# A change to a kernel

A Trainium2 kernel in raw Bass. Each change is traced through the code before it is run; then its result is given, and at the end why.

## The inputs

From the reference program:

~~~python
kernel_name = 'mk_hybrid_d1_jaxref_r8_f8b460'
~~~

The reference program's inputs, by name, type and shape:

~~~text
L0_attn_a_x: float32 [4, 1024, 128]
L0_attn_a_Wqkv: float32 [128, 384]
L0_attn_a_bqkv: float32 [384]
L0_attn_a_Wout: float32 [128, 128]
L0_attn_a_bout: float32 [128]
L0_attn_b_W_qkv: float32 [128, 384]
L0_attn_b_b_qkv: float32 [384]
L0_attn_b_W_out: float32 [128, 128]
L0_attn_b_b_out: float32 [128]
L0_ffn_w_gate: int32 [384, 128]
L0_ffn_w_up: int32 [384, 128]
L0_ffn_w_down: int32 [128, 384]
~~~

## The kernel

This version passes the check below. Parts that the changes do not touch are left out, as marked.

~~~python
# ... lines 1 to 4 stand in the diff
from concourse.alu_op_type import AluOpType as ALU
# ... lines 6 to 11 stand in the diff
B, S, E, H = 4, 1024, 128, 16
HD = E // H
HIDDEN = 384
FB = HIDDEN // P
EPS = 1e-5
DEQUANT = 1.0 / 127.0
# ... lines 18 to 24 stand in the diff
CHUNKS = B * S // CHUNK
KB = S // P
# ... lines 27 to 36 stand in the diff
BUFS = 3
RING = 3
PROBS = 6
SLOT_WEIGHTS = (1, 1, 1, 0)
SEM_DMA = 16
class Plan:
    def __init__(self, causal, turn, cut, idle_steps, lead, project_at):
# ... lines 44 to 46 left out
        for f in range(2):
            for j in ([0, 3, 2, 1] if causal and f == 0 else range(KB)):
                c0 = max(0, j * P - f * CHUNK) if causal else 0
                if c0 < CHUNK:
                    self.steps.append((f, j, c0))
# ... lines 52 to 55 left out
        for f in range(2):
            for qb in range(TPC):
                for c in range(HG):
                    width = (TPC * f + qb + 1) * P if causal else S
                    for kh in range(2):
                        w = min(width - kh * CHUNK, CHUNK)
                        if w > 0:
                            stream.append((f, c, qb, kh, w, causal and kh * CHUNK + w == width))
# ... lines 64 to 66 left out
        slots = [0 if i >= n - idle_steps else weight * (CHUNK - self.steps[s][2])
                 for i, (_, s) in enumerate(self.turn_steps) for weight in SLOT_WEIGHTS]
        total_c, total_s = sum(x[4] for _, x in jobs), sum(slots)
        placed, k, done_c, done_s = [], 0, 0, 0
        for w in slots:
            done_s += w
            slot = []
            while k < len(jobs) and (done_c + jobs[k][1][4] / 2) * total_s <= done_s * total_c:
                slot.append(jobs[k])
                done_c += jobs[k][1][4]
                k += 1
            placed.append(slot)
# ... lines 79 to 81 left out
        for i, (dw, s) in enumerate(self.turn_steps):
# ... lines 83 to 86 left out
            for jw, x in (y for slot in self.turn_jobs[i] for y in slot):
                if self.ends_half(x):
                    self.turn_ends[i + 1].append((jw, "shift", x[0]))
        units = [("exp", s, pair) for s in range(turn) for pair in range(2)]
        events, due, start = [], {}, None
        for k, x in enumerate(stream[:cut]):
            events.append(("job", x))
            if self.ends_half(x):
                due[k + 4] = ("shift", x[0])
# ... lines 96 to 100 left out
        self.before = events + units + list(due.values())
        self.project_at = project_at
        own = [i for i, (dw, _) in enumerate(self.turn_steps) if dw == 0]
        self.last_jobs = [[[x for x in slot if x[0] == 0] for slot in self.turn_jobs[i]] for i in own]
        self.last_ends = [[x for x in self.turn_ends[i] if x[0] == 0] for i in own]
        self.units_before = sum(kind != "job" for kind, *_ in self.before)
        self.units_turn = 2 * n + sum(map(len, self.turn_ends))
        self.units_all = (self.units_before + (WINDOWS - 1) * self.units_turn + 2 * len(own)
                          + sum(map(len, self.last_ends)) + 1)
        self.jobs_before, self.jobs_turn = cut, len(jobs)
        self.jobs_all = WINDOWS * len(stream)
        assert self.units_turn % 2 == 0
    def ends_half(self, job):
        f, c, qb, kh, _, _ = job
        return (c, qb, kh) == (HG - 1, TPC - 1, 0 if self.causal and f == 0 else 1)
PLANS = [Plan(causal=False, turn=3, cut=32 + 22, idle_steps=0, lead=7, project_at=(6, 8, 11)), Plan(causal=True, turn=2, cut=None, idle_steps=1, lead=12, project_at=(2, 4, 8))]
def transformer_pair_kernel(nc, x_in, wqkv_a, bqkv_a, wout_a, bout_a, wqkv_b, bqkv_b, wout_b, bout_b,
                            w_gate, w_up, w_down, out):
# ... lines 119 to 127 stand in the diff
        def sem(name):
            return ctx.enter_context(nc.semaphore(name))
        psum = ctx.enter_context(nc.psum_tensor("psum", [P, 8, CHUNK], F32))
        x = sb("x", [P, TILES, E], F32)
        first_stats = sb("first_stats", [P, TILES, 6], F32)
        first_moments = sb("first_moments", [P, 6, TILES], F32)
        stats = sb("stats", [P, 3, TPC, 6], F32)
        moments = sb("moments", [P, 3, 6, TPC], F32)
        power = sb("power", [P, TILES], F32)
        xn = sb("xn", [P, 2, TPC, E], F32)
        xt = sb("xt", [P, 2, CHUNK], F32)
# ... lines 139 to 157 stand in the diff
        att = sb("att", [P, WINDOWS, KB, HG * HD], F32)
        ot = sb("ot", [P, TPC, E], F32)
        ot_t = sb("ot_t", [P, CHUNK], F32)
        hid = sb("hid", [P, FB, CHUNK], F32)
        wqkv = sb("wqkv", [P, 2, 3, E], F32)
        wout = sb("wout", [P, 2, E], F32)
        bias_row = sb("bias_row", [1, 2, 4, E], F32)
# ... lines 165 to 167 left out
        wsize = 3 * FB * P
        wint = early[:, 0:wsize].bitcast(I32).rearrange("p (k c d) -> p k c d", k=3, c=FB)
        wflt = early[:, wsize:2 * wsize].rearrange("p (k c d) -> p k c d", k=3, c=FB)
        wqkv_raw = early[:, 2 * wsize:2 * wsize + 6 * E].rearrange("p (l n) -> p l n", l=2)
        bias_raw = early[0:1, 2 * wsize + 6 * E:2 * wsize + 12 * E].rearrange("p (l n) -> p l n", l=2)
        wffn = sb("wffn", [P, 3, FB, P], F32)
        ident = sb("ident", [P, P], F32)
# ... lines 175 to 181 stand in the diff
        zeroed = sem("zeroed")
        consts_ready = sem("consts_ready")
        v_set = sem("v_set")
        operands_zeroed = sem("operands_zeroed")
        ones_ready = sem("ones_ready")
        wqkv_ready = sem("wqkv_ready")
        wflt_ready = sem("wflt_ready")
        setup_psum = sem("setup_psum")
        setup_ready = sem("setup_ready")
        moment_steps = [sem(f"moment_steps{k}") for k in range(3)]
        var_ready = [sem(f"var_ready{k}") for k in range(3)]
        rstd_ready = [sem(f"rstd_ready{k}") for k in range(3)]
        xn_ready = [sem(f"xn_ready{k}") for k in range(2)]
        xt_psum = [sem(f"xt_psum{k}") for k in range(2)]
        xt_ready = [sem(f"xt_ready{k}") for k in range(2)]
# ... lines 197 to 205 stand in the diff
        vwin_ready = sem("vwin_ready")
        x_biased = sem("x_biased")
        ring_full = sem("ring_full")
        ring_free = sem("ring_free")
        begun = sem("begun")
        negmax_ready = sem("negmax_ready")
        shift_begun = sem("shift_begun")
        shift_ready = sem("shift_ready")
        shift_loaded = [sem(f"shift_loaded{f}") for f in range(2)]
        scores_ready = sem("scores_ready")
# ... lines 216 to 231 left out
        def wait(eng, s, value):
            if isinstance(value, int) and value <= 0:
                return
            eng.wait_ge(s, value)
        def windows(eng, body, turns):
            assert turns % BUFS == 0
            with eng.Fori(0, turns // BUFS) as i:
                for p in range(BUFS):
                    body(i * BUFS + p, p, i)
        def pipeline(eng, body, first=0):
            for n in range(first, 2):
                body(n, n % 2, n)
            with eng.Fori(1, CHUNKS // 2 - 1) as i:
                for p in range(2):
                    body(i * 2 + p, p, 2)
            for n in range(CHUNKS - 2, CHUNKS):
                body(n, n % 2, n)
# ... lines 249 to 252 left out
        def _(sp):
            def load_x(c, loaded):
                sp.dma_start(x[:, c * TPC:(c + 1) * TPC, :], x_tiles[:, c * TPC:(c + 1) * TPC, :]).then_inc(loaded, SEM_DMA)
            load_x(0, x_loaded[0])
            for l, (w, b, bo) in enumerate(((wqkv_a, bqkv_a, bout_a), (wqkv_b, bqkv_b, bout_b))):
                sp.dma_start(wqkv_raw[:, l, :], w).then_inc(qkv_weights_loaded, SEM_DMA)
                sp.dma_start(bias_raw[0:1, l, :], b.rearrange("(o n) -> o n", o=1)).then_inc(qkv_weights_loaded, SEM_DMA)
                sp.dma_start(bias_row[0:1, l, 3, :], bo.rearrange("(o n) -> o n", o=1)).then_inc(qkv_weights_loaded, SEM_DMA)
# ... lines 261 to 263 left out
            for k, w in enumerate((w_gate, w_up)):
                sp.dma_start(wint[:, k], w.rearrange("(c p) d -> p c d", p=P)).then_inc(other_weights_loaded, SEM_DMA)
            sp.dma_start(wint[:, 2], w_down.rearrange("d (c p) -> d c p", p=P)).then_inc(other_weights_loaded, SEM_DMA)
            for l, w in enumerate((wout_a, wout_b)):
                sp.dma_start(wout[:, l, :], w).then_inc(other_weights_loaded, SEM_DMA)
            def store_parts(layer, i, half):
                n = layer * CHUNKS + i * 2 + half
# ... lines 271 to 292 stand in the diff
                        store_parts(layer, i, half)
# ... lines 294 to 300 stand in the diff
                        store_parts(layer, i, half)
                for p in range(2):
                    sp.wait_ge(parts_stored[p], (layer + 1) * B * STORES)
                load_operands(1, 1)
# ... lines 305 to 311 stand in the diff
                    if kind != "job":
                        unit += 1
                def turn(w, buf, ends, load):
                    if load:
                        sp.wait_ge(sums_done, layer * WINDOWS * PLANS[0].n + w * plan.n + 1)
                        load_operands(w + 2, (buf + 2) % BUFS)
                    unit = unit_base + plan.units_before
                    for end in ends:
                        unit += 2
                        for dw, kind, f in end:
                            if kind == "shift":
                                shift_to_operand(f, (buf + dw) % BUFS, w * plan.units_turn + unit)
                            unit += 1
                windows(sp, lambda w, buf, lap: turn(w, buf, plan.turn_ends, True), WINDOWS - 1 - BUFS)
                for w in range(WINDOWS - 1 - BUFS, WINDOWS - 1):
                    turn(w, w % BUFS, plan.turn_ends, w + 2 < WINDOWS)
                turn(WINDOWS - 1, (WINDOWS - 1) % BUFS, plan.last_ends, False)
            for c in range(CHUNKS):
                sp.wait_ge(x_new, CHUNKS + c + 1)
                sp.dma_start(out_tiles[:, c * TPC:(c + 1) * TPC, :], x[:, c * TPC:(c + 1) * TPC, :]).then_inc(stored, SEM_DMA)
            sp.wait_ge(stored, CHUNKS * SEM_DMA)
        @block.gpsimd
        def _(pool):
            nc.gpsimd.memset(zeros[:], 0.0).then_inc(zeroed, 1)
# ... lines 336 to 369 stand in the diff
                half_base = layer * 2 * WINDOWS
                def copy_v(w, buf):
                    nc.gpsimd.tensor_copy(vwin[:, buf, :], v[:, bass.ds(w * VW, VW + VPAD)]).then_inc(vwin_ready, 1)
# ... lines 373 to 381 stand in the diff
                    if kind == "shift":
                        split_shift(0, what[0])
                pool.wait_ge(xn_ready[0], (layer + 1) * CHUNKS)
                nc.gpsimd.tensor_tensor(x[:], x[:], bvo[:, layer, 1:2, :].broadcast_to([P, TILES, E]), ALU.add).then_inc(x_biased, 1)
                def turn(w, buf, ends, copy):
                    if copy:
                        pool.wait_ge(sums_done, sums_base + w * plan.n + 1)
                        copy_v(w + 2, (buf + 2) % BUFS)
                    for end in ends:
                        for dw, kind, f in end:
                            if kind == "shift":
                                split_shift(w + dw, f)
                windows(pool, lambda w, buf, lap: turn(w, buf, plan.turn_ends, True), WINDOWS - 1 - BUFS)
                for w in range(WINDOWS - 1 - BUFS, WINDOWS - 1):
                    turn(w, w % BUFS, plan.turn_ends, w + 2 < WINDOWS)
                turn(WINDOWS - 1, (WINDOWS - 1) % BUFS, plan.last_ends, False)
                inverse_deviation(1, moments[:, 2], layer * CHUNKS + 1)
                def middle(n, buf, m):
                    out_stage, _, _, qkv_stage = stages(layer, m)
                    g = layer * CHUNKS + n
                    if qkv_stage:
# ... lines 403 to 416 stand in the diff
            def copy_xt(g, buf, bank):
                act.wait_ge(xt_psum[0], g + 1)
                wait(act, qkv_psum, 3 * (g - 1))
                nc.scalar.copy(xt[:, buf, :], psum[:, bank, :]).then_inc(xt_ready[0], 1)
            def take_qk(layer, g, buf, banks):
# ... lines 422 to 433 stand in the diff
                    copy_xt(n + 1, 1 - buf, 1 - buf)
                take_qk(0, n, buf, 2 + 3 * buf)
            pipeline(act, first_chunk)
            for layer, plan in enumerate(PLANS):
                unit_base = layer * PLANS[0].units_all
                sums_base = layer * WINDOWS * PLANS[0].n
                half_base = layer * 2 * WINDOWS
                def exp_unit(w, wmod, s, pair, unit, static_unit):
                    f, j, c0 = plan.steps[s]
                    bank = 2 * (static_unit % 2)
                    slot = (wmod * 2 * plan.n + 2 * s + pair) % PROBS
                    act.wait_ge(scores_ready, unit + 1)
                    if pair == 0:
# ... lines 447 to 449 left out
                    nc.scalar.activation(probs[:, slot, :, c0:], psum[:, bank:bank + 2, c0:], ACT.Exp,
                                         scale=SCORE_SCALE).then_inc(probs_ready, 1)
                def copy_sums(w, f):
                    act.wait_ge(sums_done, sums_base + w * plan.n + plan.half_end[f] + 1)
                    nc.scalar.copy(sums[:, f, :], psum[:, 7, :]).then_inc(sums_ready, 1)
                def copy_unit(w, kind, f, unit, static_unit):
                    bank = 2 * (static_unit % 2)
                    act.wait_ge(scores_ready, unit + 1)
                    if kind == "shift":
                        rows = SHIFT_PARTS * HG * TPC
                        nc.scalar.copy(shift_rows[:, f, :], psum[0:rows, bank, 0:P // 2].bitcast(BF16)).then_inc(probs_ready, 1)
                    else:
                        act.wait_ge(att_ready, half_base + 2 * w + f + 1)
                        src = psum[:, bank, :].rearrange("p (t h m) -> p t h m", t=TPC, h=HG)[:, :, :, 0:VH]
                        nc.scalar.copy(att_raw[:, f], src).then_inc(probs_ready, 1)
                def gather_heads(n, buf):
                    g = layer * CHUNKS + n
                    wait(act, ot_psum, g)
                    windows_of = bass.ds((n - buf) * (GROUPS // 2), GROUPS) if not isinstance(n, int) else \
                        slice(n // 2 * GROUPS, (n // 2 + 1) * GROUPS)
                    src = att[:, windows_of, TPC * buf:TPC * (buf + 1), :].rearrange("p g t e -> p t g e")
                    nc.scalar.copy(ot[:].rearrange("p t (g e) -> p t g e", g=GROUPS), src).then_inc(ot_ready, 1)
                def copy_ot(n, bank):
                    g = layer * CHUNKS + n
                    act.wait_ge(ot_psum, g + 1)
                    wait(act, oproj_psum, g)
                    nc.scalar.copy(ot_t[:], psum[:, bank, :]).then_inc(ot_t_ready, 1)
                def copy_ffn_xt(n, bank):
                    g = layer * CHUNKS + n
                    act.wait_ge(xt_psum[1], g + 1)
                    wait(act, gate_up_psum, 2 * FB * g)
                    nc.scalar.copy(ffn_xt[:], psum[:, bank, :]).then_inc(xt_ready[1], 1)
# ... lines 482 to 490 left out
                def turn(w, buf, steps, ends, unit, static_unit, between=None):
                    for i, ((dw, s), end) in enumerate(zip(steps, ends)):
                        for pair in range(2):
                            exp_unit(w + dw, (buf + dw) % BUFS, s, pair, unit + pair, static_unit + pair)
# ... lines 495 to 499 left out
                        for jw, kind, f in end:
                            copy_unit(w + jw, kind, f, unit, static_unit)
# ... lines 502 to 505 left out
                if layer == 0:
                    for k in range(3):
                        act.wait_ge(setup_psum, 2 + k)
                        nc.scalar.copy(wffn[:, k].rearrange("p c d -> p (c d)"), psum[:, k, 0:HIDDEN]).then_inc(setup_ready, 1)
                unit = unit_base
                for kind, *what in plan.before:
# ... lines 512 to 515 left out
                    if kind != "job":
                        unit += 1
                windows(act, lambda w, buf, lap: turn(w, buf, plan.turn_steps, plan.turn_ends, w * plan.units_turn + unit,
                                                 buf * plan.units_turn + unit), WINDOWS - 1)
                last, last_buf = WINDOWS - 1, (WINDOWS - 1) % BUFS
# ... lines 521 to 524 left out
                def silu(g, buf, c):
                    act.wait_ge(gate_up_psum, 2 * FB * g + 2 * c + 1)
                    if c == 0:
                        wait(act, down_psum, g)
                    nc.scalar.activation(hid[:, c, :], psum[:, 2 + 2 * (c % 2), :], ACT.Silu).then_inc(silu_ready, 1)
                def middle(n, buf, m):
                    out_stage, ffn_stage, _, qkv_stage = stages(layer, m)
                    g = layer * CHUNKS + n
                    if out_stage:
                        if m == 0:
                            act.wait_ge(att_ready, half_base + 2 * WINDOWS + 2)
# ... lines 536 to 542 left out
                    if qkv_stage:
# ... lines 544 to 547 left out
                pipeline(act, middle, -1)
        @block.vector
        def _(dve):
            dve.sem_inc(att_ready, 2)
            def row_moments(k, st, mo, first_tile, tiles, count):
                for t in range(tiles):
                    ins = nc.vector.bn_stats(st[:, t, :], x[:, bass.ds(first_tile + t, 1), :].rearrange("p o e -> p (o e)"))
                ins.then_inc(moment_steps[k], 1)
                s = st.rearrange("p t s -> p s t")
                dve.wait_ge(moment_steps[k], 3 * count + 1)
                nc.vector.tensor_tensor(mo[:, 2], s[:, 1], s[:, 4], ALU.add)
                nc.vector.tensor_tensor(mo[:, 3], s[:, 1], s[:, 4], ALU.subtract)
                nc.vector.tensor_tensor(mo[:, 4], s[:, 2], s[:, 5], ALU.add).then_inc(moment_steps[k], 1)
                dve.wait_ge(moment_steps[k], 3 * count + 2)
                nc.vector.tensor_scalar(mo[:, 0], mo[:, 2], 0.5, None, ALU.mult)
                nc.vector.tensor_scalar(mo[:, 4], mo[:, 4], 1.0 / E, EPS, ALU.mult, ALU.add)
# ... lines 564 to 566 left out
                nc.vector.tensor_tensor(mo[:, 5], mo[:, 3], mo[:, 4], ALU.add).then_inc(var_ready[k], 1)
            def normalise(k, n, mo, column, out, before):
                wait(dve, xt_psum[k], before)
                for t in range(TPC):
                    ins = nc.vector.tensor_scalar(out[:, t, :], x[:, bass.ds(n * TPC + t, 1), :].rearrange("p o e -> p (o e)"),
                                                  mo[:, 0, bass.ds(column + t, 1)], mo[:, 1, bass.ds(column + t, 1)],
                                                  ALU.subtract, ALU.mult)
                ins.then_inc(xn_ready[k], 1)
            def add_to_x(n, bank, done):
                tiles = bass.ds(n * TPC, TPC)
                nc.vector.tensor_tensor(x[:, tiles, :], psum[:, bank, :].rearrange("p (t e) -> p t e", e=E), x[:, tiles, :],
                                        ALU.add).then_inc(done, 1)
            def split_chunk(layer, n, buf, v_bank):
                g = layer * CHUNKS + n
                dve.wait_ge(qkv_psum, 3 * (g + 1))
                bv = bvo[:, layer, 0, :].rearrange("p (g c d) -> p g c d", g=GROUPS, d=HD)
                vb = v[:, bass.ds((n - buf) * (GROUPS * VW // 2), GROUPS * VW)].rearrange("p (g k c d) -> p g k c d", g=GROUPS, k=KB, d=VH)
                for t in range(TPC):
                    src = psum[:, v_bank, t * P:(t + 1) * P].rearrange("p (g c d) -> p g c d", g=GROUPS, d=HD)
# ... lines 586 to 596 stand in the diff
                                                src.rearrange("p (h t d) -> p t h d", t=3, d=HD))
                ins.then_inc(wqkv_ready, 1)
            def first_row_moments(n, chunks, count):
                tiles = slice(n * TPC, (n + chunks) * TPC)
                row_moments(2, first_stats[:, tiles], first_moments[:, :, tiles], n * TPC, chunks * TPC, count)
            dve.wait_ge(x_loaded[0], SEM_DMA)
            first_row_moments(0, 1, 0)
            dve.wait_ge(qkv_weights_loaded, 6 * SEM_DMA)
            order_columns(0)
            dve.wait_ge(rstd_ready[2], 1)
            normalise(0, 0, first_moments, 0, xn[:, 0], 0)
            order_columns(1)
            dve.wait_ge(x_loaded[1], SEM_DMA)
            first_row_moments(1, 1, 1)
            dve.wait_ge(rstd_ready[2], 2)
            normalise(0, 1, first_moments, TPC, xn[:, 1], 0)
            dve.wait_ge(x_loaded[2], (CHUNKS - 2) * SEM_DMA)
            first_row_moments(2, CHUNKS - 2, 2)
            dve.wait_ge(rstd_ready[2], 3)
# ... lines 616 to 621 left out
            pipeline(dve, first_chunk)
            dve.wait_ge(other_weights_loaded, 5 * SEM_DMA)
            nc.vector.tensor_scalar(wflt, wint, DEQUANT, None, ALU.mult).then_inc(wflt_ready, 1)
            for layer, plan in enumerate(PLANS):
                job_base = layer * PLANS[0].jobs_all
                unit_base = layer * PLANS[0].units_all
                half_base = layer * 2 * WINDOWS
                def run_job(job, index, static_index):
                    f, c, qb, kh, width, diagonal = job
                    slot = static_index % RING
                    src, dst = psum[:, 4 + slot, 0:width], maxima[:, f, c, qb, kh:kh + 1]
                    dve.wait_ge(ring_full, index + 1)
                    if diagonal:
                        dve.sem_inc(begun, 1)
                        nc.vector.tensor_tensor_reduce(out=junk[:, slot, 0:width], in0=src, in1=mask[:, CHUNK - width:], scale=1.0,
                                                       scalar=LOWEST, op0=ALU.add, op1=ALU.max, accum_out=dst).then_inc(ring_free, 1)
                    else:
                        nc.vector.tensor_reduce(dst, src, AX_X, ALU.max).then_inc(ring_free, 1)
                def negate_max(f, index):
                    dve.wait_ge(ring_free, index)
                    src = maxima[:, f, :, :, 0:1] if plan.causal and f == 0 else maxima[:, f]
                    nc.vector.tensor_reduce(negmax[:, f, :].rearrange("p (h t) -> p h t", h=HG), src, AX_X, ALU.max,
                                            negate=True).then_inc(negmax_ready, 1)
                def invert_denominators(w, f, unit):
                    dve.wait_ge(probs_ready, unit + 1)
                    nc.vector.reciprocal(rden[:, f], att_raw[:, f, :, :, HD]).then_inc(rden_ready, 1)
                def scale_sums(w, f):
                    dve.wait_ge(rden_ready, half_base + 2 * w + f + 1)
                    dst = att[:, bass.ds(w, 1), TPC * f:TPC * (f + 1), :].rearrange("p o t (h d) -> p (o t) h d", h=HG)
                    nc.vector.tensor_tensor(dst, att_raw[:, f, :, :, 0:HD],
                                            rden[:, f].rearrange("p t (h o) -> p t h o", o=1).broadcast_to([P, TPC, HG, HD]),
# ... lines 653 to 660 left out
                def normalise_rows(n):
                    g = layer * CHUNKS + n
                    dve.wait_ge(rstd_ready[1], g + 1)
# ... lines 664 to 723 left out
                def middle(n, buf, m):
                    out_stage, ffn_stage, residual_stage, qkv_stage = stages(layer, m)
# ... lines 726 to 733 left out
                    def gate(c):
                        dve.wait_ge(silu_ready, FB * (g + 1) + c + 1)
                        dve.wait_ge(gate_up_psum, 2 * FB * (g + 1) + 2 * c + 2)
                        nc.vector.tensor_tensor(hid[:, c, :], psum[:, 3 + 2 * (c % 2), :], hid[:, c, :], ALU.mult).then_inc(hid_ready, 1)
                    if ffn_stage:
                        gate(0)
                    if qkv_stage:
                        dve.wait_ge(rstd_ready[0], g + 1)
# ... lines 742 to 749 left out
                    if qkv_stage:
                        if m == 0:
                            dve.wait_ge(vwin_ready, WINDOWS)
                        split_chunk(1, n, buf, 1)
                pipeline(dve, middle, -1)
        @block.tensor
        def _(pe):
            mm = nc.tensor.matmul
            pe.wait_ge(consts_ready, 1)
            pe.wait_ge(wqkv_ready, 2)
            for l in range(2):
                for t in range(2):
                    mm(psum[:, 6, 2 * l + t:2 * l + t + 1], bias_row[0:1, l, t, :], ones[0:1, 0:1], start=True, stop=True)
            for l in range(2):
                mm(psum[:, 7, 2 * l * E:2 * l * E + E], ones[0:1, :], bias_row[0:1, l, 2, :], start=True, stop=True)
                ins = mm(psum[:, 7, 2 * l * E + E:2 * l * E + 2 * E], ones[0:1, :], bias_row[0:1, l, 3, :], start=True, stop=True)
            ins.then_inc(setup_psum, 1)
            def transpose_tiles(src, bank):
                for t in range(TPC):
                    ins = nc.tensor.transpose(psum[:, bank, t * P:(t + 1) * P], src[:, t, :], ident[:])
                return ins
            def transpose_xn(g, buf, bank):
                pe.wait_ge(xn_ready[0], g + 1)
                transpose_tiles(xn[:, buf], bank).then_inc(xt_psum[0], 1)
            def qkv_products(layer, g, buf, qk_banks, v_bank):
                pe.wait_ge(xt_ready[0], g + 1)
                for t in range(2):
                    mm(psum[:, qk_banks + t, :], wqkv[:, layer, t, :], xt[:, buf, :], start=True, stop=True).then_inc(qkv_psum, 1)
                for t in range(TPC):
                    ins = mm(psum[:, v_bank, t * P:(t + 1) * P], xt[:, buf, t * P:(t + 1) * P], wqkv[:, layer, 2, :],
                             start=True, stop=True)
                ins.then_inc(qkv_psum, 1)
            transpose_xn(0, 0, 0)
            def first_chunk(n, buf, m):
                if m + 1 < CHUNKS:
                    wait(pe, xt_ready[0], n)
                    transpose_xn(n + 1, 1 - buf, 1 - buf)
                wait(pe, qk_ready, 2 * (n - 1))
                wait(pe, v_ready, n - 1)
                qkv_products(0, n, buf, 2 + 3 * buf, 4 + 3 * buf)
            pe.wait_ge(setup_ready, 1)
            pipeline(pe, first_chunk)
            def transpose_weights(k):
                for c in range(FB):
                    ins = nc.tensor.transpose(psum[:, k, c * P:(c + 1) * P], wflt[:, k, c, :], ident[:])
                ins.then_inc(setup_psum, 1)
            for layer, plan in enumerate(PLANS):
# ... lines 797 to 799 left out
                unit_base = layer * PLANS[0].units_all
                sums_base = layer * WINDOWS * PLANS[0].n
                half_base = layer * 2 * WINDOWS
                def run_job(lap, buf, job, index, static_index):
                    f, c, qb, kh, width, _ = job
                    slot = 4 + static_index % RING
                    wait(pe, ring_free, index - RING + 1)
# ... lines 807 to 827 stand in the diff
                    half = half_base + 2 * w + f
                    wait(pe, probs_ready, unit - 1)
# ... lines 830 to 836 stand in the diff
                def weighted_sums(w, buf, s, unit):
                    f, j, c0 = plan.steps[s]
                    if s == 0:
                        pe.wait_ge(vwin_ready, layer * WINDOWS + w + 1)
                    if s == plan.half_start[f]:
                        wait(pe, sums_ready, half_base + 2 * w + f)
                    pe.wait_ge(probs_ready, unit + 2)
                    for c in range(HG):
                        slot = (buf * 2 * plan.n + 2 * s + c // 2) % PROBS
                        at = (j * HG + c) * VH
                        ins = mm(psum[32 * c:32 * c + 32, 7, c0:], vwin[:, buf, at:at + 32], probs[:, slot, c % 2, c0:],
                                 start=(j == 0), stop=(s == plan.half_end[f]), tile_position=(0, 32 * c))
                    ins.then_inc(sums_done, 1)
                def transpose_ot(n, bank):
                    g = layer * CHUNKS + n
                    pe.wait_ge(ot_ready, g + 1)
                    wait(pe, xt_ready[1], g)
                    transpose_tiles(ot, bank).then_inc(ot_psum, 1)
                def project(n):
                    g = layer * CHUNKS + n
                    pe.wait_ge(ot_t_ready, g + 1)
                    wait(pe, x_mid, g)
                    for t in range(TPC):
                        ins = mm(psum[:, 6, t * P:(t + 1) * P], ot_t[:, t * P:(t + 1) * P], wout[:, layer, :], start=True, stop=True)
                    ins.then_inc(oproj_psum, 1)
                def transpose_ffn_xn(n, bank):
                    pe.wait_ge(xn_ready[1], layer * CHUNKS + n + 1)
                    transpose_tiles(ffn_xn, bank).then_inc(xt_psum[1], 1)
# ... lines 865 to 872 left out
                def turn(w, buf, lap, steps, jobs, ends, index, static_index, unit, static_unit, between=None):
                    prev = (0, plan.turn - 1, unit - 2)
                    for i, ((dw, s), slots, end) in enumerate(zip(steps, jobs, ends)):
                        for part in range(4):
                            for jw, job in slots[part]:
                                run_job(lap + (buf + jw) // BUFS, (buf + jw) % BUFS, job, index, static_index)
                                index, static_index = index + 1, static_index + 1
                            if part < 2:
                                scores(w + dw, (buf + dw) % BUFS, s, part, unit + part, static_unit + part)
                            elif part == 2:
                                weighted_sums(w + prev[0], (buf + prev[0]) % BUFS, prev[1], prev[2])
                        prev = (dw, s, unit)
                        unit, static_unit = unit + 2, static_unit + 2
                        for jw, kind, f in end:
                            transpose_unit(w + jw, kind, f, unit, static_unit)
# ... lines 888 to 892 left out
                for kind, *what in plan.before:
                    if kind == "job":
# ... lines 895 to 902 left out
                    if kind == "shift":
                        transpose_unit(0, "shift", what[0], unit, unit)
                    else:
                        s, pair = what
# ... lines 907 to 921 left out
                def middle(n, buf, m):
                    out_stage, ffn_stage, _, qkv_stage = stages(layer, m)
# ... lines 924 to 926 left out
                    def gate_up(c):
                        wait(pe, hid_ready, FB * (g + 1) + (0 if c < 2 else 1))
                        for k in range(2):
                            mm(psum[:, 2 + 2 * (c % 2) + k, :], wffn[:, k, c, :], ffn_xt[:], start=True, stop=True).then_inc(gate_up_psum, 1)
                    def down(tiles):
                        for t in tiles:
                            for c in range(FB):
                                ins = mm(psum[:, 7, t * P:(t + 1) * P], hid[:, c, t * P:(t + 1) * P], wffn[:, 2, c, :],
# ... lines 935 to 942 left out
                    if ffn_stage:
                        if layer == 0:
                            wait(pe, qk_ready, 2 * (g + CHUNKS))
                        gate_up(1)
                        gate_up(2)
                    if qkv_stage:
                        wait(pe, v_ready, g + CHUNKS)
# ... lines 950 to 954 left out
                    if ffn_stage:
                        pe.wait_ge(hid_ready, FB * (g + 2))
                        wait(pe, x_new, g + 1)
# ... lines 958 to 981 left out
~~~

## The check

Each version is built for the chip and then run in the instruction-level simulator with its race detector on. The run must end, and the outputs must be finite and agree with the reference within bounds. A version can fail by a data race, a semaphore race, a deadlock, NaN or inf, wrong values, a read of memory that it has not written, or a refusal by the build. The simulator fills memory that was never written with NaN and refuses most reads of bytes that still belong to an earlier tile. The race detector takes semaphore waits and drains, with what follows from them, as order. Queue order serves between TensorE's matmuls and transposes, except in the row-tile case below; on another engine it does not order a compute instruction's write after an earlier compute instruction's read, whatever the distance. It also counts as data races, when nothing orders them, two engines on one PSUM bank and 32-partition quadrant, reads included; two matmuls from different row tiles of one tiling mode into one bank and quadrant; and two Pool instructions in which different Q7 cores both read or both write the same 16 partitions, the cores being counted from each operand's start partition. A wait on an engine's compute instruction covers its earlier compute instructions. Most reads of SBUF or PSUM bytes last written under another tensor's name are refused, padding included.

## Change 1, to the kernel above

~~~diff
--- before.py
+++ after.py
@@ -1,4 +1,3 @@
-import struct
 from contextlib import ExitStack
 import concourse.bass as bass
 from concourse import mybir
@@ -6,6 +5,7 @@
 ACT = mybir.ActivationFunctionType
 F32 = mybir.dt.float32
 BF16 = mybir.dt.bfloat16
+F32R = mybir.dt.float32r
 I32 = mybir.dt.int32
 AX_X = mybir.AxisListType.X
 P = 128
@@ -18,7 +18,6 @@
 SCORE_SCALE = float(HD) ** -0.5
 MASKED = -1.0e30
 LOWEST = -3.0e38
-PAIR_OF_ONES = struct.unpack("<f", bytes.fromhex("803f803f"))[0]
 TILES = B * S // P
 CHUNK = 512
 TPC = CHUNK // P
@@ -27,10 +26,15 @@
 HG = 4
 GROUPS = H // HG
 WINDOWS = B * GROUPS
-PARTS = 3
+PARTS = 2
 PD = PARTS * HD
-SHIFT_ROW = 96
+TILE_ROWS = 64
+PAIRS = HG // 2
+GUARD_ROW = 2 * PD
+SHIFT_ROW = GUARD_ROW + 1
 SHIFT_PARTS = 2
+JOB_ROWS = GUARD_ROW + 1
+SCORE_ROWS = SHIFT_ROW + SHIFT_PARTS
 VH = HD + 1
 VW = KB * HG * VH
 VPAD = 32 - VH
@@ -119,9 +123,9 @@
     x_tiles = x_in.rearrange("b (t p) e -> p (b t) e", p=P)
     out_tiles = out.rearrange("b (t p) e -> p (b t) e", p=P)
     STORES = 2 * PARTS * SEM_DMA
-    LOADS = (4 * PARTS - 1) * SEM_DMA
-    q_parts = nc.dram_tensor("q_parts", [WINDOWS, HG, PD, S], BF16, kind="Internal").ap()
-    k_parts = nc.dram_tensor("k_parts", [WINDOWS, HG, PD, S], BF16, kind="Internal").ap()
+    LOADS = 2 * 7 * SEM_DMA
+    q_parts = nc.dram_tensor("q_parts", [WINDOWS, HG, PD, S], F32, kind="Internal").ap()
+    k_parts = nc.dram_tensor("k_parts", [WINDOWS, HG, PD, S], F32, kind="Internal").ap()
     with ExitStack() as ctx:
         def sb(name, shape, dt):
             return ctx.enter_context(nc.sbuf_tensor(name, shape, dt))
@@ -139,19 +143,18 @@
         ffn_xn = sb("ffn_xn", [P, TPC, E], F32)
         ffn_xt = sb("ffn_xt", [P, CHUNK], F32)
         qk = sb("qk", [P, 2, 2, CHUNK], F32)
-        rem = sb("rem", [P, 2, 2, CHUNK], F32)
-        parts = sb("parts", [P, 2, PARTS, 2, CHUNK], BF16)
+        parts = sb("parts", [P, 2, PARTS, 2, CHUNK], F32)
         v = sb("v", [P, WINDOWS * VW + VPAD], F32)
         vwin = sb("vwin", [P, BUFS, VW + VPAD], F32)
-        qop = sb("qop", [P, BUFS, 2, HG, CHUNK], BF16)
-        kop = sb("kop", [P, BUFS, HG, S], BF16)
+        qop = sb("qop", [P, BUFS, 2, PAIRS, CHUNK], F32)
+        kop = sb("kop", [P, BUFS, PAIRS, S], F32)
         probs = sb("probs", [P, PROBS, 2, CHUNK], F32)
         junk = sb("junk", [P, RING, CHUNK], BF16)
         maxima = sb("maxima", [P, 2, HG, TPC, 2], F32)
         negmax = sb("negmax", [P, 2, HG * TPC], F32)
         zeros = sb("zeros", [P, HG * TPC], F32)
-        shift = sb("shift", [P, 2, SHIFT_PARTS, HG * TPC], BF16)
-        shift_rows = sb("shift_rows", [SHIFT_PARTS * HG * TPC, 2, P], BF16)
+        shift = sb("shift", [P, 2, 2, SHIFT_PARTS, PAIRS, TPC], BF16)
+        shift_rows = sb("shift_rows", [SHIFT_PARTS * HG * TPC, 2, P], F32)
         sums = sb("sums", [P, 2, CHUNK], F32)
         att_raw = sb("att_raw", [P, 2, TPC, HG, VH], F32)
         rden = sb("rden", [P, 2, TPC, HG], F32)
@@ -175,7 +178,8 @@
         ident_bf = sb("ident_bf", [P, P], BF16)
         ones = sb("ones", [1, P], F32)
         mask = sb("mask", [P, CHUNK], F32)
-        key_mask = sb("key_mask", [P, P], BF16)
+        key_mask = sb("key_mask", [P, 2, P], BF16)
+        half_ident = sb("half_ident", [P, TILE_ROWS], BF16)
         x_loaded = [sem(f"x_loaded{k}") for k in range(3)]
         qkv_weights_loaded = sem("qkv_weights_loaded")
         other_weights_loaded = sem("other_weights_loaded")
@@ -197,9 +201,7 @@
         qkv_psum = sem("qkv_psum")
         qk_ready = sem("qk_ready")
         part1_ready = sem("part1_ready")
-        rem_ready = sem("rem_ready")
         part2_ready = sem("part2_ready")
-        part3_ready = sem("part3_ready")
         v_ready = sem("v_ready")
         parts_stored = [sem(f"parts_stored{p}") for p in range(2)]
         operands_loaded = [sem(f"operands_loaded{p}") for p in range(BUFS)]
@@ -271,22 +273,23 @@
                 cols, sequence = slice(half * CHUNK, (half + 1) * CHUNK), bass.ds(i, 1)
                 q_dst = q_parts.rearrange("(b g) h (i d) t -> b i (g h) d t", g=GROUPS, d=HD)
                 k_dst = k_parts.rearrange("(b g) h (i d) t -> b i (g h) d t", g=GROUPS, d=HD)
-                for k, ready in enumerate((part1_ready, part2_ready, part3_ready)):
+                for k, ready in enumerate((part1_ready, part2_ready)):
                     sp.wait_ge(ready, n + 1)
                     sp.dma_start(q_dst[sequence, k, :, :, cols].rearrange("o h d t -> (o h) d t"),
                                  parts[:, half, k, 0, :]).then_inc(parts_stored[half], SEM_DMA)
                     sp.dma_start(k_dst[sequence, k, :, :, cols].rearrange("o h d t -> (o h) d t"),
                                  parts[:, half, k, 1, :]).then_inc(parts_stored[half], SEM_DMA)
             def load_operands(w, buf):
-                for s in range(PARTS):
-                    rows = slice(s * PD, (s + 1) * PD)
+                q_heads = q_parts[bass.ds(w, 1)].rearrange("o (r i) d t -> i d (o r) t", i=2)
+                k_heads = k_parts[bass.ds(w, 1)].rearrange("o (r i) d t -> i d (o r) t", i=2)
+                for i in range(2):
+                    base = TILE_ROWS * i
                     for f in range(2):
-                        q_src = q_parts[bass.ds(w, 1), :, :, f * CHUNK:(f + 1) * CHUNK].rearrange("o h r t -> r (o h) t")
-                        sp.dma_start(qop[rows, buf, f], q_src).then_inc(operands_loaded[buf], SEM_DMA)
-                    k_src, split = k_parts[bass.ds(w, 1)].rearrange("o h r t -> r (o h) t"), (s + 1) * PD - s * HD
-                    sp.dma_start(kop[rows.start:split, buf], k_src[s * HD:]).then_inc(operands_loaded[buf], SEM_DMA)
-                    if s:
-                        sp.dma_start(kop[split:rows.stop, buf], k_src[:s * HD]).then_inc(operands_loaded[buf], SEM_DMA)
+                        for row in (base, base + PD):
+                            sp.dma_start(qop[row:row + PD, buf, f],
+                                         q_heads[i, :, :, f * CHUNK:(f + 1) * CHUNK]).then_inc(operands_loaded[buf], SEM_DMA)
+                    for row, part in ((base, slice(0, PD)), (base + PD, slice(HD, PD)), (base + PD + HD, slice(0, HD))):
+                        sp.dma_start(kop[row:row + part.stop - part.start, buf], k_heads[i, part]).then_inc(operands_loaded[buf], SEM_DMA)
             for layer, plan in enumerate(PLANS):
                 with sp.Fori(0, B // 2) as i:
                     for half in range(2):
@@ -294,7 +297,8 @@
                 for p in range(2):
                     sp.wait_ge(parts_stored[p], (layer * B + B // 2) * STORES)
                 if layer == 0:
-                    sp.wait_ge(ones_ready, 1)
+                    sp.wait_ge(ones_ready, 2)
+                    sp.wait_ge(operands_zeroed, 2)
                 load_operands(0, 0)
                 with sp.Fori(B // 2, B) as i:
                     for half in range(2):
@@ -305,7 +309,10 @@
                 unit = unit_base = layer * PLANS[0].units_all
                 def shift_to_operand(f, buf, unit):
                     sp.wait_ge(probs_ready, unit + 1)
-                    sp.dma_start(qop[SHIFT_ROW:SHIFT_ROW + SHIFT_PARTS, buf, f], shift_rows[:, f, :]).then_inc(shift_loaded[f], SEM_DMA)
+                    for i in range(2):
+                        row, half = TILE_ROWS * i + SHIFT_ROW, SHIFT_PARTS * PAIRS * TPC
+                        dst = qop[row:row + SHIFT_PARTS, buf, f]
+                        sp.dma_start(dst, shift_rows[half * i:half * (i + 1), f, :]).then_inc(shift_loaded[f], SEM_DMA)
                 for kind, *what in plan.before:
                     if kind == "shift":
                         shift_to_operand(what[0], 0, unit)
@@ -336,34 +343,36 @@
             nc.gpsimd.memset(ident[:], 0.0).then_inc(zeroed, 1)
             nc.gpsimd.memset(mask[:], 0.0).then_inc(zeroed, 1)
             nc.gpsimd.memset(key_mask[:], 0.0).then_inc(zeroed, 1)
+            nc.gpsimd.memset(half_ident[:], 0.0).then_inc(zeroed, 1)
             nc.gpsimd.memset(ones[:], 1.0)
             nc.gpsimd.memset(power[:], -0.5)
-            pool.wait_ge(zeroed, 4)
+            pool.wait_ge(zeroed, 5)
             nc.gpsimd.affine_select(out=ident[:], in_=ident[:], compare_op=ALU.not_equal, fill=1.0, base=0,
                                     pattern=[[-1, P]], channel_multiplier=1).then_inc(zeroed, 1)
             nc.gpsimd.affine_select(out=mask[:, CHUNK - P:], in_=mask[:, CHUNK - P:], compare_op=ALU.is_ge, fill=MASKED, base=0,
-                                    pattern=[[-1, P]], channel_multiplier=1)
-            nc.gpsimd.affine_select(out=key_mask[:], in_=key_mask[:], compare_op=ALU.is_ge, fill=MASKED, base=0,
-                                    pattern=[[1, P]], channel_multiplier=-1)
-            pool.wait_ge(zeroed, 5)
+                                    pattern=[[-1, P]], channel_multiplier=1).then_inc(zeroed, 1)
+            pool.wait_ge(zeroed, 7)
+            for i in range(2):
+                rows = slice(TILE_ROWS * i, TILE_ROWS * (i + 1))
+                nc.gpsimd.affine_select(out=key_mask[rows], in_=key_mask[rows], compare_op=ALU.is_ge, fill=MASKED, base=0,
+                                        pattern=[[TILE_ROWS, 2], [-1, P]], channel_multiplier=1).then_inc(zeroed, 1)
+                pool.wait_ge(zeroed, 8 + 2 * i)
+                nc.gpsimd.affine_select(out=half_ident[rows], in_=half_ident[rows], compare_op=ALU.not_equal, fill=1.0, base=0,
+                                        pattern=[[-1, TILE_ROWS]], channel_multiplier=1).then_inc(zeroed, 1)
+                pool.wait_ge(zeroed, 9 + 2 * i)
             nc.gpsimd.tensor_copy(ident_bf[:], ident[:]).then_inc(consts_ready, 1)
             def inverse_deviation(k, mo, count):
                 pool.wait_ge(var_ready[k], count)
                 nc.gpsimd.tensor_tensor(mo[:, 1], mo[:, 5], power[:, 0:mo.shape[-1]], ALU.pow).then_inc(rstd_ready[k], 1)
-            def third_part(g, buf):
-                pool.wait_ge(part2_ready, g + 1)
-                wait(pool, parts_stored[buf], (g - buf) * (STORES // 2))
-                nc.gpsimd.tensor_tensor(parts[:, buf, 2], rem[:, buf], parts[:, buf, 1], ALU.subtract).then_inc(part3_ready, 1)
             inverse_deviation(2, first_moments[:, :, 0:TPC], 1)
             nc.gpsimd.memset(v[:], 1.0).then_inc(v_set, 1)
             inverse_deviation(2, first_moments[:, :, TPC:2 * TPC], 2)
-            pool.wait_ge(operands_zeroed, 2)
             pool.wait_ge(rstd_ready[2], 2)
-            nc.gpsimd.memset(kop[SHIFT_ROW:SHIFT_ROW + SHIFT_PARTS].rearrange("p u h t -> p (u h t)").bitcast(F32),
-                             PAIR_OF_ONES).then_inc(ones_ready, 1)
-            pool.wait_ge(ones_ready, 1)
+            for i in range(2):
+                row = TILE_ROWS * i + GUARD_ROW
+                nc.gpsimd.memset(kop[row:row + 1 + SHIFT_PARTS], 1.0).then_inc(ones_ready, 1)
+                pool.wait_ge(ones_ready, i + 1)
             inverse_deviation(2, first_moments[:, :, 2 * TPC:], 3)
-            pipeline(pool, lambda n, buf, m: third_part(n, buf))
             for layer, plan in enumerate(PLANS):
                 pool.wait_ge(v_ready, (layer + 1) * CHUNKS)
                 sums_base = layer * WINDOWS * PLANS[0].n
@@ -373,9 +382,11 @@
                 def split_shift(w, f):
                     half = half_base + 2 * w + f
                     pool.wait_ge(negmax_ready, half + 1)
-                    nc.gpsimd.tensor_tensor(shift[:, f, 0, :], negmax[:, f, :], zeros[:], ALU.add).then_inc(shift_begun, 1)
+                    whole = negmax[:, f, :].rearrange("p (r i t) -> p i r t", r=PAIRS, i=2)
+                    nothing = zeros[:].rearrange("p (r i t) -> p i r t", r=PAIRS, i=2)
+                    nc.gpsimd.tensor_tensor(shift[:, f, :, 0], whole, nothing, ALU.add).then_inc(shift_begun, 1)
                     pool.wait_ge(shift_begun, half + 1)
-                    nc.gpsimd.tensor_tensor(shift[:, f, 1, :], negmax[:, f, :], shift[:, f, 0, :], ALU.subtract).then_inc(shift_ready, 1)
+                    nc.gpsimd.tensor_tensor(shift[:, f, :, 1], whole, shift[:, f, :, 0], ALU.subtract).then_inc(shift_ready, 1)
                 copy_v(0, 0)
                 copy_v(1, 1)
                 for kind, *what in plan.before:
@@ -403,14 +414,14 @@
                         inverse_deviation(0, moments[:, buf], g + 1)
                     if out_stage:
                         inverse_deviation(1, moments[:, 2], g + 3)
-                    if qkv_stage:
-                        third_part(g + CHUNKS, buf)
                 pipeline(pool, middle, -1)
         @block.scalar
         def _(act):
             act.wait_ge(zeroed, 1)
-            for tile in (qop[64:P].rearrange("p u f h t -> p (u f h t)"), kop[64:P].rearrange("p u h t -> p (u h t)")):
-                nc.scalar.copy(tile.bitcast(F32), zeros[64:P, 0:1].broadcast_to([P - 64, BUFS * HG * S // 2])).then_inc(operands_zeroed, 1)
+            for i in range(2):
+                rows = slice(TILE_ROWS * i + GUARD_ROW, TILE_ROWS * i + SCORE_ROWS)
+                nc.scalar.copy(qop[rows].rearrange("p u f r t -> p (u f r t)").bitcast(F32R),
+                               zeros[rows, 0:1].broadcast_to([SCORE_ROWS - GUARD_ROW, BUFS * PAIRS * S])).then_inc(operands_zeroed, 1)
             act.wait_ge(setup_psum, 1)
             nc.scalar.copy(bqk[:].rearrange("p l t -> p (l t)"), psum[:, 6, 0:4])
             nc.scalar.copy(bvo[:].rearrange("p l t e -> p (l t e)"), psum[:, 7, :]).then_inc(setup_ready, 1)
@@ -422,12 +433,12 @@
                 for t in range(2):
                     act.wait_ge(qkv_psum, 3 * g + t + 1)
                     if t == 0:
-                        wait(act, rem_ready, g - 1)
+                        wait(act, part2_ready, g - 1)
                     nc.scalar.activation(qk[:, buf, t, :], psum[:, banks + t, :], ACT.Identity,
                                          bias=bqk[:, layer, t:t + 1]).then_inc(qk_ready, 1)
                 act.wait_ge(qk_ready, 2 * (g + 1))
                 wait(act, parts_stored[buf], (g - buf) * (STORES // 2))
-                nc.scalar.copy(parts[:, buf, 0], qk[:, buf]).then_inc(part1_ready, 1)
+                nc.scalar.copy(parts[:, buf, 0].bitcast(F32R), qk[:, buf]).then_inc(part1_ready, 1)
             copy_xt(0, 0, 0)
             def first_chunk(n, buf, m):
                 if m + 1 < CHUNKS:
@@ -586,11 +597,8 @@
                     ins = nc.vector.tensor_tensor(vb[:, :, TPC * buf + t, :, 0:HD], src, bv, ALU.add)
                 ins.then_inc(v_ready, 1)
                 dve.wait_ge(part1_ready, g + 1)
-                wait(dve, part3_ready, g - 1)
-                nc.vector.tensor_tensor(rem[:, buf], qk[:, buf], parts[:, buf, 0], ALU.subtract).then_inc(rem_ready, 1)
-                dve.wait_ge(rem_ready, g + 1)
                 wait(dve, parts_stored[buf], (g - buf) * (STORES // 2))
-                nc.vector.tensor_copy(parts[:, buf, 1], rem[:, buf]).then_inc(part2_ready, 1)
+                nc.vector.tensor_tensor(parts[:, buf, 1], qk[:, buf], parts[:, buf, 0], ALU.subtract).then_inc(part2_ready, 1)
             def order_columns(l):
                 for dst, src in ((wqkv[:, l], wqkv_raw[:, l]), (bias_row[0:1, l, 0:3], bias_raw[:, l])):
                     ins = nc.vector.tensor_copy(dst.rearrange("p t (h d) -> p t h d", d=HD),
@@ -807,21 +815,28 @@
                     if (f, c, qb, kh) == (0, 0, 0, 0):
                         earlier = layer * len(range(buf, WINDOWS, BUFS))
                         pe.wait_ge(operands_loaded[buf], (lap + earlier + 1) * LOADS)
-                    mm(psum[:, slot, 0:width], qop[0:SHIFT_ROW, buf, f, c, qb * P:(qb + 1) * P], kop[0:SHIFT_ROW, buf, c, kh * CHUNK:kh * CHUNK + width],
-                       start=True, stop=True).then_inc(ring_full, 1)
+                    rows, r = slice(TILE_ROWS * (c % 2), TILE_ROWS * (c % 2) + JOB_ROWS), c // 2
+                    mm(psum[:, slot, 0:width], qop[rows, buf, f, r, qb * P:(qb + 1) * P].bitcast(F32R),
+                       kop[rows, buf, r, kh * CHUNK:kh * CHUNK + width].bitcast(F32R), start=True, stop=True).then_inc(ring_full, 1)
                 def scores(w, buf, s, pair, unit, static_unit):
                     f, j, c0 = plan.steps[s]
                     bank = 2 * (static_unit % 2)
                     if s == plan.half_start[f] and pair == 0:
-                        pe.wait_ge(shift_loaded[f], (layer * WINDOWS + w + 1) * SEM_DMA)
+                        pe.wait_ge(shift_loaded[f], (layer * WINDOWS + w + 1) * 2 * SEM_DMA)
                     wait(pe, probs_ready, unit - 1)
                     diagonal = plan.causal and j * P >= f * CHUNK
                     for h in range(2):
-                        c = 2 * pair + h
-                        ins = mm(psum[:, bank + h, c0:], kop[:, buf, c, j * P:(j + 1) * P], qop[:, buf, f, c, c0:],
+                        rows = slice(TILE_ROWS * h, TILE_ROWS * h + SCORE_ROWS)
+                        ins = mm(psum[:, bank + h, c0:], kop[rows, buf, pair, j * P:(j + 1) * P].bitcast(F32R),
+                                 qop[rows, buf, f, pair, c0:].bitcast(F32R),
                                  start=True, stop=not diagonal)
-                        if diagonal:
-                            ins = mm(psum[:, bank + h, c0:c0 + P], ident_bf[:], key_mask[:], start=False, stop=True)
+                    if diagonal:
+                        for part in range(2):
+                            at = c0 + TILE_ROWS * part
+                            for h in range(2):
+                                rows = slice(TILE_ROWS * h, TILE_ROWS * (h + 1))
+                                ins = mm(psum[:, bank + h, at:at + TILE_ROWS], key_mask[rows, part, :], half_ident[rows],
+                                         start=False, stop=part == 1)
                     ins.then_inc(scores_ready, 1)
                 def transpose_unit(w, kind, f, unit, static_unit):
                     bank = 2 * (static_unit % 2)
@@ -830,7 +845,7 @@
                     if kind == "shift":
                         pe.wait_ge(shift_ready, half + 1)
                         nc.tensor.transpose(psum[0:SHIFT_PARTS * HG * TPC, bank, 0:P // 2].bitcast(BF16),
-                                            shift[:, f].rearrange("p k n -> p (k n)"), ident_bf[:]).then_inc(scores_ready, 1)
+                                            shift[:, f].rearrange("p i k r t -> p (i k r t)"), ident_bf[:]).then_inc(scores_ready, 1)
                     else:
                         pe.wait_ge(sums_ready, half + 1)
                         transpose_tiles(sums[:, f, :].rearrange("p (t q) -> p t q", t=TPC), bank).then_inc(scores_ready, 1)
~~~

### Trace

1. Hunks in order.
 - `struct` and `PAIR_OF_ONES` go and `F32R` comes. `PARTS` becomes 2, so PD=16, GUARD_ROW=32, SHIFT_ROW=33, JOB_ROWS=33, SCORE_ROWS=35, PAIRS=2.
 - LOADS=224, STORES=64; DRAM parts become F32.
 - `rem` goes; `parts`, `qop`, `kop`, `shift_rows` become F32; `shift` and `key_mask` are reshaped; `half_ident` is new.
 - `rem_ready` and `part3_ready` go.
 - SP: two stores per half and part pair, 14 loads per window, two shift DMAs, new waits on `ones_ready` and `operands_zeroed`.
 - Pool: masks built by halves, ones memset in two pieces, `third_part` removed, `split_shift` permuted.
 - ACT: zero rows, F32R part. DVE: one subtraction. PE: row-tiled jobs, scores and masks; shift transpose view.

2. Space. `rem` frees 8192 bytes. `parts` goes 12288 to 16384, `qop` and `kop` stay at 24576 each, `shift_rows` adds 512, `key_mask` 256, `half_ident` 128. The net is a fall.

3. Load layout. Each i issues 2 halves × 2 rows of q plus 3 of k, 7 in all; two i give 14×16=224=`LOADS`. For i=1, base=64: q parts land on 64–79 and 80–95. k lands on 64–79 (parts 1,2), 80–87 (`slice(8,16)`, part 2) and 88–95 (`slice(0,8)`, part 1). The products are p1p1, p2p2, p1p2, p2p1, which is the full product. `"o (r i) d t -> i d (o r) t"` puts head 2r+i at tile i, pair r. `run_job` uses `c % 2` and `c // 2`; `scores` uses h and `pair`; `probs` is read at c//2, c%2. All agree.

4. Unwritten rows? Jobs read 0–32 and 64–96, scores 0–34 and 64–98. ACT zeroes `qop` rows 32–34 and 96–98; 3·2·2·512=6144 equals `BUFS * PAIRS * S`. Pool writes 1.0 to `kop` 32–34 and 96–98. Loads cover 0–31 and 64–95. SP waits `ones_ready` 2 and `operands_zeroed` 2 before `load_operands(0, 0)`, and PE waits `operands_loaded`, so the chain reaches PE. Shift rows are overwritten later by DMA, and no job touches rows 33 or 34. Every byte read has a writer.

5. Could the new SP waits stall? ACT needs only `zeroed` 1. Pool needs `rstd_ready[2]` 2, from x chunk 1, whose load is not behind this wait as far as the printed lines show; the old `ones_ready` wait had the same source. No cycle appears.

6. Part pipeline. At g=2, buf 0, ACT waits `part2_ready` 1: DVE has finished chunk 0, reading both `qk[:,0]` and `parts[:,0,0]`, and that DVE instruction itself waited `part1_ready` 1, so ACT's read is covered. `parts_stored[0]` must reach 2·32=64, exactly chunk 0's four stores. At g=15: buf 1, wait `part2_ready` 14 and 14·32=448, the seven earlier odd chunks. DVE writes part 2 after the same store count. `part2_ready` also replaces the protection `rem_ready` gave. Removing Pool's `third_part` takes away only waits on `part2_ready` and `parts_stored`; Pool's later reads keep `v_ready`, `xn_ready`, `negmax_ready` and `var_ready`.

7. Pool neighbours. `zeroed` counts: five memsets, 5; ident 6, mask 7, wait 7. i=0: key_mask 8, wait 8, half_ident 9, wait 9. i=1: 10, wait 10, 11, wait 11. An operand starting at 64 uses other Q7 cores than a full one; the Trainium skill (GPSIMD Engine Reference) says consecutive Pool instructions are no barrier between cores. Each start change has a wait here. The memsets at 32 and 96 sit between the `rstd_ready` wait and the `ones_ready` waits 1 and 2, so they are fenced too.

8. Mask values. `key_mask[q, part, m]` keeps 0 when q+64·part−m ≥ 0, else −1e30. `half_ident` is an identity of 64 for each half if the channel counts from the operand's start. Then out[m,n]=key_mask[n,part,m], written at c0+64·part+n: key m against query 64·part+n, the causal rule. The Trainium skill does not say how the channel is counted in a sliced select; the two separate half calls fit counting from the start. If counting were absolute, the second half would be wrong in layer 1. That stays a residual doubt.

9. Row tiles in PSUM. Do rows 0–34 and 64–98 meet in one bank? Scores put h in `bank + h`, and masks for h use rows 64h into the same `bank + h`, so each bank sees one row tile per unit. Bank reuse waits `probs_ready` unit−1, meaning unit−2's reader is done. Jobs alternate row tiles over banks 4,5,6: index 3 in bank 4 waits `ring_free` 1, from DVE's read of job 0. No same-bank row-tile overlap is left. The score matmul has `start=True` over c0: and masks `start=False` on its columns, so the bits are set and they add. The last instruction's increment covers earlier matmuls, which complete in order.

10. Jobs with K=33 and scores with K=35 both exceed 32 rows, hence 64-row tiles at 0 or 64. Output is 128 partitions, widths at most 512 fp32, one bank. Key mask pairs bf16 with bf16; score operands are both F32R. Starts 32, 64, 96 are quadrant starts.

11. Shift. `negmax` order (h t), h=2r+i, is viewed as i r t. Transposed row = 16i+8k+4r+t. SP sends rows 16i..16i+15 into [2,2,512], where flattening gives k, r, 128t+q: it matches. Two DMAs give 32 per window and PE waits multiples of 32. At the last window of layer 1, 32·32=1024. Reuse of `shift_rows` is behind PE's wait on `shift_loaded`, through later units.

12. Does the build accept F32R reads of bytes written as F32 (DMA, `kop` memset)? The stationary ones are exact and part 1 was rounded by ACT. Part 2 is a small remainder, so its loss at the matmul is second order. The Trainium skill does not say that a producer must be F32R. `early` is defined on unprinted lines, so nothing is concluded from it.

13. Weighing: synchronisation counts, layouts and banks all close. The riskiest new access is the two row tiles' score writes with mask accumulation, closed by `psum[:, bank + h, ...]` and `wait(pe, probs_ready, unit - 1)`. What remains is the F32R acceptance of step 12 and the channel origin of step 8. The forecast is a pass.

Verdict before the run: it passes the check (chance of passing: 77 in 100).

### Result

The version passed the check. It also gave the right result on a Trainium2 chip.

## Why change 1 passed

A near version failed with a data race:

~~~text
RaceCondition: Serialization hazard (Pool instruction with Q7 core 4 reading SBUF partitions 64-79 then Pool instruction with Q7 core 0 reading SBUF partitions 64-79): the earlier instruction is Pool instruction #14 and engine Pool is only synchronized with Pool instructions through #9 when the current instruction issues; two Q7 cores both reading, or both writing, the same 16 SBUF partitions at the same time can corrupt data and hang the Pool engine (seen on trn2 hardware). Make the Pool engine wait for the earlier instruction's completion before it issues the current one.
Earlier instruction:
[cut]
~~~

From that version to this one:

~~~diff
--- before.py
+++ after.py
@@ -351,12 +351,14 @@
                                     pattern=[[-1, P]], channel_multiplier=1).then_inc(zeroed, 1)
             nc.gpsimd.affine_select(out=mask[:, CHUNK - P:], in_=mask[:, CHUNK - P:], compare_op=ALU.is_ge, fill=MASKED, base=0,
-                                    pattern=[[-1, P]], channel_multiplier=1)
+                                    pattern=[[-1, P]], channel_multiplier=1).then_inc(zeroed, 1)
+            pool.wait_ge(zeroed, 7)
             for i in range(2):
                 rows = slice(TILE_ROWS * i, TILE_ROWS * (i + 1))
                 nc.gpsimd.affine_select(out=key_mask[rows], in_=key_mask[rows], compare_op=ALU.is_ge, fill=MASKED, base=0,
-                                        pattern=[[TILE_ROWS, 2], [-1, P]], channel_multiplier=1)
+                                        pattern=[[TILE_ROWS, 2], [-1, P]], channel_multiplier=1).then_inc(zeroed, 1)
+                pool.wait_ge(zeroed, 8 + 2 * i)
                 nc.gpsimd.affine_select(out=half_ident[rows], in_=half_ident[rows], compare_op=ALU.not_equal, fill=1.0, base=0,
-                                        pattern=[[-1, TILE_ROWS]], channel_multiplier=1)
-            pool.wait_ge(zeroed, 6)
+                                        pattern=[[-1, TILE_ROWS]], channel_multiplier=1).then_inc(zeroed, 1)
+                pool.wait_ge(zeroed, 9 + 2 * i)
             nc.gpsimd.tensor_copy(ident_bf[:], ident[:]).then_inc(consts_ready, 1)
             def inverse_deviation(k, mo, count):
@@ -366,7 +368,9 @@
             nc.gpsimd.memset(v[:], 1.0).then_inc(v_set, 1)
             inverse_deviation(2, first_moments[:, :, TPC:2 * TPC], 2)
+            pool.wait_ge(rstd_ready[2], 2)
             for i in range(2):
                 row = TILE_ROWS * i + GUARD_ROW
                 nc.gpsimd.memset(kop[row:row + 1 + SHIFT_PARTS], 1.0).then_inc(ones_ready, 1)
+                pool.wait_ge(ones_ready, i + 1)
             inverse_deviation(2, first_moments[:, :, 2 * TPC:], 3)
             for layer, plan in enumerate(PLANS):
~~~

The easiest place to break was Pool's mask building. The full-height `ident` and `mask` selects start at partition 0, so core 4 reads partitions 64-79. `key_mask[rows]` with i=1 starts at 64, so core 0 reads those same partitions.

The rule comes from the message and the stated check: two cores reading, or both writing, the same 16 partitions must be ordered by a wait or an explicit drain. The skill's GPSIMD page says that consecutive Pool instructions are no barrier between cores.

Five memsets bring `zeroed` to 5, ident makes 6 and mask 7. `pool.wait_ge(zeroed, 7)` therefore finishes both full reads before any half-height select. The waits at 8, 9, 10 and 11 order the rest, and the last one precedes the full `tensor_copy` of `ident`.

The near version had no increment on the mask select and no wait inside the loop. Its message reports core 4 then core 0 reading 64-79, with Pool synchronised only through #9 while #14 was outstanding. The message does not name the two instructions, but their operands do. Before `tensor_copy`, only the full-height `ident` and `mask` selects read 64-79 with core 4, and only the i=1 `key_mask` and `half_ident` selects read them with core 0. The i=1 `key_mask` select comes first.

The waits around the `kop` memsets fence a similar start change for writes. No run is shown that lacks only those waits.

The trace in hindsight. The forecast was right. Step 7 decided it: its counts 5, 6, 7 and waits 8, 9, 10, 11 recount correctly, and it tied them to the change of start partition. Step 9 closes the row-tile banks, step 4 the operand rows and step 6 the semaphore replacements. 

The result settles step 8's doubt: the second-half masks give right values, which fits a channel counted from the operand's start. It settles step 12's doubt as well, since the build accepted the F32R reads and the values held. Step 12's "second order" was a guess about size. Step 5 leaned partly on unprinted x-load lines.

To carry over. When full-height Pool work is split into slices starting at another partition, count the Q7 cores from each operand's start, and check for a completion wait between instructions where different cores both read or both write the same 16 partitions.
